# A change to a kernel

A Trainium2 kernel in raw Bass. Each change is traced through the code before it is run; then its result is given, and at the end why.

## The inputs

From the reference program:

~~~python
kernel_name = 'mk_adj_ffn_d2_adj_r2_13e86f'
~~~

The reference program's inputs, by name, type and shape:

~~~text
x: float32 [128, 128, 128]
adj: int32 [128, 128]
L0_gnn_W: float32 [128, 128]
L0_gnn_a: float32 [256, 1]
L0_ffn_gamma: float32 [128]
L0_ffn_beta: float32 [128]
L0_ffn_Wr: float32 [128, 8]
L0_ffn_br: float32 [8]
L0_ffn_W1: float32 [8, 128, 256]
L0_ffn_b1: float32 [8, 256]
L0_ffn_W2: float32 [8, 256, 128]
L0_ffn_b2: float32 [8, 128]
L1_gnn_W: float32 [128, 128]
L1_gnn_a: float32 [256, 1]
L1_ffn_router_w: float32 [32, 128]
L1_ffn_router_b: float32 [32]
L1_ffn_W1: float32 [32, 128, 32]
L1_ffn_b1: float32 [32, 32]
L1_ffn_W2: float32 [32, 32, 128]
L1_ffn_b2: float32 [32, 128]
~~~

## The kernel

This version passes the check below. Parts that the changes do not touch are left out, as marked.

~~~python
from contextlib import ExitStack
import concourse.bass as bass
from concourse import mybir
F32 = mybir.dt.float32
BF16 = mybir.dt.bfloat16
I32 = mybir.dt.int32
U32 = mybir.dt.uint32
ALU = mybir.AluOpType
ACT = mybir.ActivationFunctionType
AX = mybir.AxisListType
P = 128
NGRAPH = 128
G = 4
T = G * P
NG = NGRAPH // G
NTOK = NGRAPH * P
E0, H0 = 8, 256
E1, H1 = 32, 32
EPS = 1e-5
SLOPE = (0.2, 0.01)
MASKED = -(2.0 ** 100)
REGION = NTOK + 2 * P
NB = (E0 * (E0 - 1) // 2, E1)
NTILE = (NTOK // P + NB[0] - 1, NTOK // P + NB[1])
QUADS = NTILE[1] // 4
DUMMY = (NB[0] // 2 * REGION, NB[1] // 2 * REGION)
ROW = 132
WLO, WHI, RS, ID = 128, 129, 130, 131
RA = ROW
NOWHERE = 1 << 20
EW = H0 + 2
PW = 2 * EW
VW = H1 + 1 + P
XW = P + 1
TWOS = [(t, 2) for t in range(0, NTILE[0] - 1, 2)] + [(t, 1) for t in range(NTILE[0] // 2 * 2, NTILE[0])]
OF_TILE = [(j, t - a) for j, (a, k) in enumerate(TWOS) for t in range(a, a + k)]
NX, NS, ND = 7, 10, 4
HALF = NS // 2
BATCH = ([(0, 2), (2, 2)] + [(4 * b, 4) for b in range(1, NG // 4 - 1)] + [(NG - 4, 2), (NG - 2, 2)],
         [(2 * b, 2) for b in range(NG // 2)])
ORDER = [(l * NG + g, k) for l in range(2) for g, k in BATCH[l]]
OF_GROUP = {g + d: b for b, (g, k) in enumerate(ORDER) for d in range(k)}
LAST = {g + k - 1: b for b, (g, k) in enumerate(ORDER)}
def parts(b):
    g, k = ORDER[b]
    i = g % NG + k - 1 + 6
    if k < 4:
        return i, i, i, i + 1
    return (i, i + 1, i + 2, i + 3) if i < NG - 1 else (i, i + 1, i + 1, i + 2)
PART = [[{parts(b)[p]: b for b in range(len(ORDER)) if ORDER[b][0] // NG == l} for p in range(4)] for l in range(2)]
RB = 4 * G
LOGITS = (T - G * E0, T - G * E1)
def program(nc, x, adj, W_0, a_0, gamma, beta, Wr, br, W1_0, b1_0, W2_0, b2_0,
            W_1, a_1, rw, rb, W1_1, b1_1, W2_1, b2_1, out):
    with ExitStack() as ctx:
        def sb(name, shape, dt=F32):
            return ctx.enter_context(nc.sbuf_tensor(name, shape, dt))
        sems = {}
        def sem(name):
            if name not in sems:
                sems[name] = ctx.enter_context(nc.semaphore(name))
            return sems[name]
        def after(eng, name, n, per=1, k=None):
            if n >= 0:
                eng.wait_ge(sem(name), per * n + (per if k is None else k))
        bank = [ctx.enter_context(nc.psum_tensor(f"bank{i}", [P, T], F32)) for i in range(8)]
        TP, XP, HB, SM = bank[0], bank[1], bank[4], bank[7]
        SB, AB = bank[2:4], bank[5:7]
        xs0 = nc.dram_tensor("xs0", [DUMMY[0] + P, ROW], F32, kind="Internal").ap()
        xs1 = nc.dram_tensor("xs1", [DUMMY[1] + P, ROW], F32, kind="Internal").ap()
        xs = (xs0, xs1)
        x2d = nc.dram_tensor("x2d", [NTOK, XW], F32, kind="Internal").ap()
        wpd = nc.dram_tensor("wpd", [NB[0] * P, PW], F32, kind="Internal").ap()
        orow = out.rearrange("g t f -> (g t) f")
        xg = (x.rearrange("(n g) t f -> n t g f", g=G), x2d.rearrange("(n g t) f -> n t g f", g=G, t=P))
        ident = sb("ident", [P, P])
        identb = sb("identb", [P, P], BF16)
        onesb = sb("onesb", [P, P], BF16)
        below = sb("below", [P, P], BF16)
        sel96 = sb("sel96", [96, P], BF16)
        cmat = sb("cmat", [P, P])
        eps = sb("eps", [P, 2, 2 * G])
        eps1 = sb("eps1", [P, G])
        neghalf = sb("neghalf", [P, 2 * G])
        mask = [sb(f"mask{l}", [P, P], BF16) for l in range(2)]
        wraw = [sb(f"wraw{l}", [P, P + 2]) for l in range(2)]
        wcat = [sb(f"wcat{l}", [P, P]) for l in range(2)]
        wa1 = [sb(f"wa1_{l}", [P, P]) for l in range(2)]
        wa2 = [sb(f"wa2_{l}", [P, P]) for l in range(2)]
        gcol = sb("gcol", [P, 1])
        gk = sb("gk", [P, 1])
        bcol = sb("bcol", [P, 1])
        b1row = sb("b1row", [E0 * 2, P])
        b1t = sb("b1t", [E0 * 2, P])
        bdiag = sb("bdiag", [P, E0 * 2, E0 * 2])
        wr_sb = sb("wr_sb", [P, E0])
        wrg = sb("wrg", [P, E0])
        wrc = [sb("wrc0", [P, E0]), sb("wrc1", [P, E1])]
        cl = [sb("cl0", [P, E0]), sb("cl1", [P, E1])]
        brrow = sb("brrow", [P, E0])
        rw_row = sb("rw_row", [E1, P])
        rwT = sb("rwT", [P, E1])
        w1c = sb("w1c", [P, E0, EW])
        w2s = sb("w2s", [P, E0 * H0])
        b2s = sb("b2s", [96, E0, H0], BF16)
        vt = sb("vt", [P, E1, VW])
        revi = sb("revi", [P, E1], I32)
        rev = [sb("rev0", [P, E0]), sb("rev1", [P, E1])]
        iotai = sb("iotai", [P, E1 + 1], I32)
        iota = sb("iota", [P, E1 + 1])
        tcoli = sb("tcoli", [P, 2], I32)
        tcol = sb("tcol", [P, 2])
        regi = sb("regi", [P, E1 // 2], I32)
        regf = sb("regf", [P, E1 // 2])
        first = [sb(f"first{l}", [P, NB[l] // 2, 2]) for l in range(2)]
        sgn = sb("sgn", [P, E1 // 2, 2])
        shift = sb("shift", [P, E1 // 2, 2])
        pad = sb("pad", [P, ROW])
        xb = [sb(f"xb{s}", [P, G, XW]) for s in range(NX)]
        xs_ = sb("xs_", [P, G, P])
        xT = sb("xT", [P, T])
        x1T = sb("x1T", [P, T])
        st = {k: sb(f"st{k}", [P, G, 6]) for k in "AC"}
        mv = sb("mv", [P, 2, G, 2])
        ve = sb("ve", [P, 2 * G])
        hg = [sb(f"hg{s}", [P, T]) for s in range(3)]
        nmax = sb("nmax", [P, G])
        nm = sb("nm", [P, G])
        p1 = sb("p1", [P, G, P])
        p2 = sb("p2", [P, G, P])
        pm = sb("pm", [P, G, P])
        pt = sb("pt", [P, T])
        rsum = sb("rsum", [P, G])
        rinv = [sb(f"rinv{s}", [P, G]) for s in range(3)]
        ee = sb("ee", [P, G, P])
        rl = sb("rl", [P, G, P])
        qq = sb("qq", [P, G, P])
        staged = sb("staged", [P, NS, G, ROW + 1])
        stag = [staged[:, s, :, :] for s in range(NS)]
        lgb = sb("lgb", [P, 2 * G * E1])
        lg = sb("lg", [P, 2 * G * E1])
        la = sb("la", [P, 2 * G * E1])
        lk = sb("lk", [P, 2 * G * E1])
        ma = sb("ma", [P, RB])
        mb = sb("mb", [P, RB])
        k1 = sb("k1", [P, RB])
        k2 = sb("k2", [P, RB])
        sd = sb("sd", [P, RB])
        hd = sb("hd", [P, RB])
        th = sb("th", [P, RB])
        ka = sb("ka", [P, RB])
        kb = sb("kb", [P, RB])
        kc = sb("kc", [P, RB])
        pid = sb("pid", [P, RB])
        oh = sb("oh", [P, RB * NB[0]], BF16)
        base = [sb(f"base{s}", [P, E1]) for s in range(2)]
        pos = sb("pos", [P, RB * NB[0]])
        posoh = sb("posoh", [P, RB * NB[0]])
        dst = [sb(f"dst{s}", [P, RB], U32) for s in range(ND)]
        cnt = sb("cnt", [P, E1])
        cnti = sb("cnti", [P, E1], I32)
        ntsh = sb("ntsh", [P, E1], I32)
        cum = [sb(f"cum{s}", [P, 2 * E1]) for s in range(2)]
        ge = sb("ge", [P, 2, E1])
        gc = sb("gc", [P, 2, E1])
        bk = sb("bk", [P, 2])
        start = sb("start", [P, 2])
        off = sb("off", [P, 2])
        ohb = sb("ohb", [P, 2, E1])
        rb_ = sb("rb_", [P, E1])
        rbs = sb("rbs", [P, 2])
        sgs = sb("sgs", [P, 2])
        ta = sb("ta", [P, 2])
        tb = sb("tb", [P, 2])
        tc = sb("tc", [P, 2])
        td = sb("td", [P, 2])
        fillf = sb("fillf", [P, E1])
        filli = [sb(f"filli{l}", [P, E1], I32) for l in range(2)]
        tabf = [sb(f"tabf{l}", [P, 4, 2]) for l in range(2)]
        tab = [sb(f"tab{l}", [8, P], I32) for l in range(2)]
        hqT = [sb(f"hqT{s}", [H1 + 1, T]) for s in range(2)]
        with ExitStack() as early:
            def raw(name, shape, dt=F32):
                return early.enter_context(nc.sbuf_tensor(name, shape, dt))
            adj_i = raw("adj_i", [P, P], I32)
            adj_f = raw("adj_f", [P, P])
            arow = raw("arow", [P, 2, 2, P])
            wprod = raw("wprod", [P, 2, 2, P])
            w1raw = raw("w1raw", [P, E0 * H0])
            w1g = raw("w1g", [P, E0 * H0])
            b2raw = raw("b2raw", [96, E0 * P])
            b2r = raw("b2r", [96, E0 * P])
            b2h = raw("b2h", [96, E0 * P], BF16)
            v1raw = raw("v1raw", [P, E1 * H1])
        NXI, NW, NO = 20, 6, 10
        with ExitStack() as first_mixture:
            def fm(name, shape):
                return first_mixture.enter_context(nc.sbuf_tensor(name, shape, F32))
            xi = [fm(f"xi{s}", [P, ROW]) for s in range(NXI)]
            wt = [fm(f"wt{s}", [P, PW]) for s in range(NW)]
            xn = [fm(f"xn{s}", [P, P]) for s in range(2)]
            xnT = [fm(f"xnT{s}", [P, P]) for s in range(2)]
            hT = [fm(f"hT{s}", [P, 4, P]) for s in range(2)]
            ya = [fm(f"ya{s}", [P, P]) for s in range(2)]
            ob = fm("ob", [P, NO, XW])
            st2 = [fm(f"st2_{s}", [P, 6]) for s in range(2)]
            mv2 = [fm(f"mv2_{s}", [P, 2, 2]) for s in range(2)]
            ve2 = fm("ve2", [P, 2])
        TX = [bank[0][:, 0:P], bank[1][:, 0:P]]
        HID = [bank[2][:, :].rearrange("p (j s) -> p j s", j=4), bank[3][:, :].rearrange("p (j s) -> p j s", j=4)]
        YB = [bank[4][:, 0:2 * P], bank[5][:, 0:2 * P]]
        NXQ, NOQ, NVQ = 8, 4, 5
        xq = [sb(f"xq{s}", [P, G, ROW]) for s in range(NXQ)]
        xnq = sb("xnq", [P, G, P])
        xnqT = sb("xnqT", [P, T])
        vq = [sb(f"vq{s}", [P, G, VW]) for s in range(NVQ)]
        oq = [sb(f"oq{s}", [P, G, P]) for s in range(NOQ)]
        TQ, HQ, YQ = bank[0], bank[1:3], bank[3:5]
        def numbers(engine, ap, top):
            return nc.values_load_multi_w_load_instructions(
                ap, engines=[engine], min_val=0, max_val=top,
                skip_runtime_bounds_check_because="the table is made from counts of rows")[1]
        def column(engine, l, k, t, top):
            n = min(8, NTILE[l] - t)
            return numbers(engine, tab[l][2 * k + t // P:2 * k + t // P + 1, t % P:t % P + n], top)
        def rows_out(t):
            j = OF_TILE[t][0]
            return sem(f"x2_out{j % 4}"), 16 * sum(TWOS[a][1] for a in range(j % 4, j + 1, 4))
        def g4(t):
            return t[:, :].rearrange("p (g f) -> p g f", g=G)
        block = ctx.enter_context(nc.Block())
        @block.sync
        def _(sp):
            def const(name, dst_, src):
                sp.dma_start(dst_, src).then_inc(sem(name), 16)
            def load(n):
                l, g = divmod(n, NG)
                after(sp, "x1", n - NX)
                sp.dma_start(xb[n % NX][:, :, 0:(P, XW)[l]], xg[l][g]).then_inc(sem(f"x_in{n % NX}"), 16)
            def fills(l, half):
                sp.wait_ge(sem("fill_row"), l + 1)
                for r in numbers(mybir.EngineType.SP, filli[l][0:1, 16 * half:min(16 * half + 16, NB[l])], DUMMY[l] - P):
                    sp.dma_start(xs[l][bass.ds(r, P), :], pad[:, :]).then_inc(sem(f"filled{l}"), 16)
            def scattered(l):
                for s in range(NS):
                    uses = sum(1 for n in range((l + 1) * NG) if n % NS == s)
                    sp.wait_ge(sem(f"scattered{s}"), 16 * G * uses)
                sp.wait_ge(sem(f"filled{l}"), 16 * (NB[l] + 1))
            load(0)
            const("graph_in", adj_i[:, :], adj)
            const("graph_in", wraw[0][:, 0:P], W_0)
            const("graph_in", wraw[1][:, 0:P], W_1)
            for l, a in enumerate((a_0, a_1)):
                const("graph_in", arow[:, l, :, :], a.rearrange("(o k f) u -> o k (f u)", o=1, k=2).broadcast_to([P, 2, P]))
            load(1)
            const("route_in", gcol[:, :], gamma.rearrange("(p u) -> p u", u=1))
            const("route_in", bcol[:, :], beta.rearrange("(p u) -> p u", u=1))
            const("route_in", wr_sb[:, :], Wr)
            const("route_in", brrow[:, :], br.rearrange("(u e) -> u e", u=1).broadcast_to([P, E0]))
            const("route_in", rw_row[:, :], rw)
            const("route_in", cl[1][:, :], rb.rearrange("(u e) -> u e", u=1).broadcast_to([P, E1]))
            const("w1_in", w1raw[:, :].rearrange("p (e h) -> p e h", e=E0), W1_0.rearrange("e d h -> d e h"))
            const("w1_in", b1row[:, :], b1_0.rearrange("e (c p) -> (e c) p", c=2))
            for n in range(2, NX):
                load(n)
            const("w2_in", w2s[:, :].rearrange("p (e c d) -> p (e c) d", e=E0, c=2), W2_0.rearrange("e (c p) d -> p (e c) d", c=2))
            const("b2_in", b2raw[:, :], b2_0.rearrange("(u e) d -> u (e d)", u=1).broadcast_to([96, E0 * P]))
            const("v_in", v1raw[:, :].rearrange("p (e h) -> p e h", e=E1), W1_1.rearrange("e d h -> d e h"))
            sp.wait_ge(sem("vt_zero"), 1)
            const("v2_in", vt[0:H1, :, H1 + 1:VW], W2_1.rearrange("e h d -> h e d"))
            const("v2_in", vt[H1:H1 + 1, :, H1 + 1:VW], b2_1.rearrange("(u e) d -> u e d", u=1))
            sp.dma_start(vt[0:H1, :, H1], b1_1.rearrange("e h -> h e"), allow_slow_non_contiguous=True).then_inc(sem("v2_in"), 16)
            sp.wait_ge(sem("pad"), 2)
            for l in range(2):
                sp.dma_start(xs[l][DUMMY[l]:DUMMY[l] + P, :], pad[:, :]).then_inc(sem(f"filled{l}"), 16)
            pairs = [(a, b) for a in range(E0) for b in range(a + 1, E0)]
            for n in range(NX, NG):
                load(n)
                if n == NX + 1:
                    sp.wait_ge(sem("w1c"), 1)
                    sp.wait_ge(sem("spare"), 4)
                for k in range(max(2 * (n - NX - 1), 0), min(2 * (n - NX - 1) + 2, len(pairs))):
                    for h in range(2):
                        sp.dma_start(wpd[k * P:(k + 1) * P, h * EW:(h + 1) * EW],
                                     w1c[:, pairs[k][h], :]).then_inc(sem("wpd"), 16)
            fills(0, 0)
            scattered(0)
            sp.wait_ge(sem("wpd"), 16 * 2 * len(pairs))
            sp.wait_ge(sem("table"), 1)
            for t in range(NTILE[0]):
                if t >= NXI:
                    sp.wait_ge(*rows_out(t - NXI))
                if t % 8 == 0:
                    row = column(mybir.EngineType.SP, 0, 0, t, DUMMY[0])
                    wrow = column(mybir.EngineType.SP, 0, 1, t, (NB[0] - 1) * P)
                sp.dma_start(xi[t % NXI][:, :], xs0[bass.ds(row[t % 8], P), :]).then_inc(sem(f"xi_in{t % NXI}"), 16)
                after(sp, "gelu", t - NW)
                sp.dma_start(wt[t % NW][:, :], wpd[bass.ds(wrow[t % 8], P), :]).then_inc(sem(f"wt_in{t % NW}"), 16)
            for t in range(NTILE[0] - 7, NTILE[0], 2):
                sp.wait_ge(*rows_out(t))
            for n in range(NG, 2 * NG):
                load(n)
            fills(1, 0)
            scattered(1)
            sp.wait_ge(sem("table"), 2)
            for t in range(NTILE[1]):
                j, q = divmod(t, 4)
                if q == 0 and j >= NXQ:
                    sp.wait_ge(sem(f"stored{(j - NXQ) % NOQ}"), 16 * G * ((j - NXQ) // NOQ + 1))
                if t % 8 == 0:
                    row = column(mybir.EngineType.SP, 1, 0, t, DUMMY[1])
                sp.dma_start(xq[j % NXQ][:, q, :], xs1[bass.ds(row[t % 8], P), :]).then_inc(sem(f"xq_in{j % NXQ}"), 16)
            for s in range(NOQ):
                uses = sum(1 for j in range(QUADS) if j % NOQ == s)
                sp.wait_ge(sem(f"stored{s}"), 16 * G * uses)
        @block.gpsimd
        def _(pool):
            pool.memset(ident[:, :], 0.0).then_inc(sem("zeroed"), 1)
            pool.wait_ge(sem("zeroed"), 1)
            pool.affine_select(out=ident[:, :], in_=ident[:, :], compare_op=ALU.not_equal, fill=1.0, base=0,
                               pattern=[[-1, P]], channel_multiplier=1).then_inc(sem("ident"), 1)
            pool.memset(neghalf[:, :], -0.5)
            for h in range(2):
                pool.memset(eps[:, h, h * G:(h + 1) * G], EPS)
                pool.memset(eps[:, h, (1 - h) * G:(2 - h) * G], EPS * EPS / (1.0 + EPS))
            pool.memset(eps1[:, :], EPS)
            pool.iota(revi[:, :], pattern=[[-1, E1]], base=E1, channel_multiplier=0)
            pool.iota(iotai[:, :], pattern=[[1, E1 + 1]], base=0, channel_multiplier=0)
            pool.iota(tcoli[:, :], pattern=[[P, 2]], base=0, channel_multiplier=1)
            pool.iota(regi[:, :], pattern=[[REGION, E1 // 2]], base=0, channel_multiplier=0).then_inc(sem("iotas"), 1)
            pool.memset(vt[:, :, :], 0.0).then_inc(sem("vt_zero"), 1)
            pool.memset(onesb[:, :], 1.0).then_inc(sem("onesb"), 1)
            pool.memset(pad[:, :], 0.0).then_inc(sem("pad"), 1)
            pool.wait_ge(sem("onesb"), 1)
            pool.affine_select(out=below[:, :], in_=onesb[:, :], compare_op=ALU.is_gt, fill=0.0, base=0,
                               pattern=[[1, P]], channel_multiplier=-1)
            pool.wait_ge(sem("pad"), 1)
            pool.memset(pad[:, ID:ID + 1].bitcast(I32), NOWHERE).then_inc(sem("pad"), 1)
            def spreads(l, i):
                n = l * NG + i
                h = n // HALF % 2
                enters, leaves = l == 0 and i < NG, i >= 5
                if enters:
                    after(pool, "momentsA", n)
                    after(pool, "xn_g", n - 2)
                if leaves:
                    m = n - 5
                    s = m % NS
                    after(pool, "momentsC", m)
                    if m >= NS:
                        pool.wait_ge(sem(f"scattered{s}"), 16 * G * (m // NS))
                after(pool, "rstd", n - 1)
                own = slice(0, 2 * G) if enters and leaves else slice(h * G, (h + 1) * G) if enters else slice((1 - h) * G, (2 - h) * G)
                e = eps[:, h, own] if l == 0 else eps1[:, :]
                pool.tensor_tensor(ve[:, own], mv[:, :, :, :].rearrange("p k g v -> p (k g) v")[:, own, 1], e,
                                   ALU.add).then_inc(sem("var_eps"), 1)
                after(pool, "var_eps", n)
                if enters and leaves:
                    both = staged[:, n % HALF:n % HALF + HALF + 1:HALF, :, RS]
                    (whole, half, row) = both.ap
                    to = bass.AP(tensor=both.tensor, offset=both.offset + (RA - RS) * (1 - h),
                                 ap=[list(whole), [half[0] + (RA - RS) * (2 * h - 1), 2], list(row)])
                    pool.tensor_tensor(to, ve[:, :].rearrange("p (h g) -> p h g", h=2),
                                       neghalf[:, :].rearrange("p (h g) -> p h g", h=2), ALU.pow).then_inc(sem("rstd"), 1)
                else:
                    to = stag[n % NS][:, :, RA] if enters else stag[s][:, :, RS]
                    pool.tensor_tensor(to, ve[:, own], neghalf[:, own], ALU.pow).then_inc(sem("rstd"), 1)
                if leaves:
                    pool.iota(stag[s][:, :, ID].bitcast(I32), pattern=[[P, G]], base=T * (i - 5),
                              channel_multiplier=1).then_inc(sem("ids"), 1)
            def scatter(n, half):
                l, g = divmod(n, NG)
                s, b = n % NS, OF_GROUP[n]
                after(pool, "dst", b)
                after(pool, "ids", n)
                for q in (2 * half, 2 * half + 1):
                    c = (n - ORDER[b][0]) * G + q
                    pool.indirect_dma_start(out=xs[l], out_offset=bass.IndirectOffsetOnAxis(ap=dst[b % ND][:, c:c + 1], axis=0),
                                            in_=stag[s][:, q, 0:ROW], in_offset=None).then_inc(sem(f"scattered{s}"), 16)
            def graph_layer(l):
                leave = {}
                step = 0
                for g, k in BATCH[l]:
                    for d in range(k):
                        step = max(step + 1, parts(OF_GROUP[l * NG + g])[3])
                        leave[step] = g + d
                for i in range(max(leave) + 1):
                    if (0, 5)[l] <= i < NG + 5:
                        spreads(l, i)
                    if i in leave:
                        scatter(l * NG + leave[i], 0)
                        scatter(l * NG + leave[i], 1)
            graph_layer(0)
            for j, (a, k) in enumerate(TWOS):
                after(pool, "ob", a + k - 1)
                after(pool, "x2_rstd", j - 1)
                pool.tensor_tensor(ve2[:, 0:k], mv2[j % 2][:, 0:k, 1], eps[:, 0, 0:k], ALU.add).then_inc(sem("x2_ve"), 1)
                after(pool, "x2_ve", j)
                pool.tensor_tensor(ob[:, a % NO:a % NO + k, P], ve2[:, 0:k], neghalf[:, 0:k], ALU.pow).then_inc(sem("x2_rstd"), 1)
                after(pool, "x2_rstd", j)
                for t in range(a, a + k):
                    pool.indirect_dma_start(out=x2d, out_offset=bass.IndirectOffsetOnAxis(ap=xi[t % NXI][:, ID:ID + 1].bitcast(U32), axis=0),
                                            in_=ob[:, t % NO, :], in_offset=None, bounds_check=NTOK - 1,
                                            oob_is_err=False).then_inc(sem(f"x2_out{j % 4}"), 16)
            graph_layer(1)
            for j in range(QUADS):
                after(pool, "oq", j)
                for q in range(4):
                    pool.indirect_dma_start(out=orow, out_offset=bass.IndirectOffsetOnAxis(
                        ap=xq[j % NXQ][:, q, ID:ID + 1].bitcast(U32), axis=0),
                        in_=oq[j % NOQ][:, q, :], in_offset=None, bounds_check=NTOK - 1,
                        oob_is_err=False).then_inc(sem(f"stored{j % NOQ}"), 16)
        @block.vector
        def _(dve):
            links = [0]
            def link(op):
                op.then_inc(sem("link"), 1)
                links[0] += 1
                dve.wait_ge(sem("link"), links[0])
            def stats(k, n, src):
                l, g = divmod(n, NG)
                if k == "A":
                    after(dve, "var_eps", n - 1)
                else:
                    after(dve, "var_eps", n + 4)
                for q in range(G):
                    last = dve.bn_stats(st[k][:, q, :], src[:, q, 0:P])
                link(last)
                for q in range(G):
                    last = dve.bn_aggr(mv[:, n // HALF % 2, q, :], st[k][:, q, :])
                last.then_inc(sem(f"moments{k}"), 1)
# ... lines 432 to 485 left out
                def e8(t, lo, hi):
                    return t[lo:hi, :].rearrange("p (e d) -> p e d", e=E0)
# ... lines 488 to 514 left out
            def weights(n):
                after(dve, "exps", n)
                after(dve, "pt_ps", n - 1)
                after(dve, "er", n - 3)
                for q in range(G):
                    last = dve.scalar_tensor_tensor(pm[:, q, :], p1[:, q, :], 0.0, p2[:, q, :], ALU.max, ALU.max,
                                                    accum_out=rsum[:, q:q + 1])
                last.then_inc(sem("pm"), 1)
                after(dve, "pm", n)
                dve.reciprocal(rinv[n % 3][:, :], rsum[:, :]).then_inc(sem("rinv"), 1)
            def residual(n):
                l = n // NG
                after(dve, "er", n)
                if n >= NS:
                    dve.wait_ge(sem(f"scattered{n % NS}"), 16 * G * (n // NS))
                to = stag[n % NS][:, :, 0:P]
                if l == 0:
                    link(dve.scalar_tensor_tensor(qq[:, :, :], ee[:, :, :], 1.0, xb[n % NX][:, :, 0:P], ALU.min, ALU.add))
                    dve.tensor_tensor(to, qq[:, :, :], rl[:, :, :], ALU.add).then_inc(sem("x1"), 1)
                else:
                    dve.tensor_tensor(to, xb[n % NX][:, :, 0:P], rl[:, :, :], ALU.add).then_inc(sem("x1"), 1)
            def scores(n):
                l = n // NG
                after(dve, "s_ps", n)
                after(dve, "exps", n - 1)
                link(dve.reduce_max(nmax[:, :], g4(SB[n % 2]), AX.X, negate=True))
                dve.scalar_tensor_tensor(nm[:, :], nmax[:, :], SLOPE[l], nmax[:, :], ALU.mult, ALU.min).then_inc(sem("nm"), 1)
            def ge3(t, k, E):
                return t[:, 0:k * G * E].rearrange("p (g e) -> p g e", e=E)
            def logits(n):
                E = (E0, E1)[n // NG]
                g, k = ORDER[OF_GROUP[n]]
                after(dve, "lg_ps", n)
                after(dve, "rstd", n + 5)
                o = (n - g) * G
                dve.tensor_tensor(ge3(lgb, k, E)[:, o:o + G, :], SM[:, LOGITS[n // NG]:LOGITS[n // NG] + G * E].rearrange("p (g e) -> p g e", g=G),
                                  stag[n % NS][:, :, RS:RS + 1].broadcast_to([P, G, E]), ALU.mult).then_inc(sem("lg"), 1)
            def wide(c, k, E):
                return c[:, 0:k * G].unsqueeze(2).broadcast_to([P, k * G, E])
            def rows(t, k, E):
                return t[:, 0:E].unsqueeze(1).broadcast_to([P, k * G, E])
            def best(src, k, E, r, m, key):
                a, c = ge3(la, k, E), ge3(lk, k, E)
                link(dve.reduce_max(m[:, 0:k * G], src, AX.X))
                link(dve.tensor_tensor(a, src, wide(m, k, E), ALU.is_ge))
                link(dve.tensor_tensor(c, a, rows(r, k, E), ALU.mult))
                link(dve.reduce_max(key[:, 0:k * G], c, AX.X))
            def first0(b, k):
                E = E0
                L = ge3(lg, k, E)
                link(dve.tensor_tensor(L, ge3(lgb, k, E), rows(cl[0], k, E), ALU.add))
                best(L, k, E, rev[0], ma, k1)
            def second0(b, k):
                E = E0
                L = ge3(lg, k, E)
                link(dve.tensor_tensor(ge3(la, k, E), rows(rev[0], k, E), wide(k1, k, E), ALU.is_equal))
                link(dve.scalar_tensor_tensor(L, ge3(la, k, E), -1e38, L, ALU.mult, ALU.add))
                best(L, k, E, rev[0], mb, k2)
# ... lines 573 to 585 left out
            def route1(b, k):
                E = E1
                link(dve.tensor_tensor(ge3(lg, k, E), ge3(lgb, k, E), rows(cl[1], k, E), ALU.add))
                best(ge3(lg, k, E), k, E, rev[1], ma, k1)
                after(dve, "rank_ps", b - 1)
                dve.tensor_tensor(ge3(oh, k, E), rows(rev[1], k, E), wide(k1, k, E), ALU.is_equal).then_inc(sem("oh"), 1)
            def places(b):
                g, k = ORDER[b]
                l, w = g // NG, k * G
                B = NB[l]
# ... lines 596 to 617 left out
            def tile_table(l):
                B = NB[l]
# ... lines 620 to 712 left out
            def scaled(t):
                dve.wait_ge(sem(f"xi_in{t % NXI}"), 16 * (t // NXI + 1))
                after(dve, "xn_ps", t - 2)
                dve.tensor_scalar(xn[t % 2][:, :], xi[t % NXI][:, 0:P], xi[t % NXI][:, RS:RS + 1], None,
                                  ALU.mult).then_inc(sem("xn"), 1)
# ... lines 718 to 749 left out
            for i in range(QUADS + 2):
                j = i
                if j < QUADS:
                    dve.wait_ge(sem(f"xq_in{j % NXQ}"), 16 * 4 * (j // NXQ + 1))
                    after(dve, "xq_ps", j - 1)
                    dve.tensor_tensor(xnq[:, :, :], xq[j % NXQ][:, :, 0:P],
                                      xq[j % NXQ][:, :, RS:RS + 1].broadcast_to([P, G, P]), ALU.mult).then_inc(sem("xnq"), 1)
                j = i - 2
                if j >= 0:
                    after(dve, "yq", j)
                    if j >= NOQ:
                        dve.wait_ge(sem(f"stored{j % NOQ}"), 16 * 4 * (j // NOQ))
                    dve.scalar_tensor_tensor(oq[j % NOQ][:, :, :], YQ[j % 2][:, :].rearrange("p (g f) -> p g f", g=G), 0.0, xq[j % NXQ][:, :, 0:P], ALU.max,
                                             ALU.add).then_inc(sem("oq"), 1)
        @block.scalar
        def _(act):
            act.wait_ge(sem("ident"), 1)
            act.activation(identb[:, :], ident[:, :], ACT.Copy).then_inc(sem("identb"), 1)
            def spare(k):
                after(act, "spare_ps", k)
                if k < 4:
                    act.activation(w1c[:, 2 * k:2 * k + 2, 0:H0], TP[:, :].rearrange("p (e h) -> p e h", e=2),
                                   ACT.Copy).then_inc(sem("spare"), 1)
                else:
                    act.wait_ge(sem("v2_in"), 16 * 3)
                    act.activation(vt[:, (k - 4) * 16:(k - 3) * 16, 0:H1], TP[:, :].rearrange("p (e h) -> p e h", e=16),
                                   ACT.Copy).then_inc(sem("spare"), 1)
            def graph_layer(l):
                for i in range(NG + 8):
# ... lines 779 to 787 left out
                    if 0 <= i - 2 < NG:
# ... lines 789 to 791 left out
                        S = g4(SB[m % 2])
# ... lines 793 to 831 left out
            def fills(l):
                act.wait_ge(sem("fill_row"), l + 1)
                for r in numbers(mybir.EngineType.Activation, filli[l][0:1, 16:NB[l]], DUMMY[l] - P):
                    act.dma_start(xs[l][bass.ds(r, P), :], pad[:, :]).then_inc(sem(f"filled{l}"), 16)
# ... lines 836 to 849 left out
            for i in range(-1, QUADS + 1):
                j = i + 1
                if j < QUADS:
                    if j % 2 == 0:
                        expert = column(mybir.EngineType.Activation, 1, 1, 4 * j, (E1 - 1) * VW)
                    after(act, "yq", j - NVQ)
                    for q in range(4):
                        last = act.activation(vq[j % NVQ][:, q, :], vflat[:, bass.ds(expert[4 * (j % 2) + q], VW)], ACT.Copy)
                    last.then_inc(sem("vq"), 1)
                j = i
# ... lines 860 to 864 left out
                if j >= 0:
                    after(act, "hq_ps", j)
                    after(act, "yq", j - 2)
                    for q in range(4):
                        c = slice(q * P, (q + 1) * P)
                        last = act.activation(hqT[j % 2][0:H1, c], HQ[j % 2][0:H1, c], ACT.Relu, bias=vq[j % NVQ][0:H1, q, H1:H1 + 1])
                    last.then_inc(sem("hqT"), 1)
        @block.tensor
        def _(pe):
# ... lines 874 to 879 left out
            def routing_weights(part):
                if part == 0:
                    pe.wait_ge(sem("route_in"), 16 * 6)
                    pe.transpose(SM[:, 0:E1], rw_row[:, :], ident[0:E1, 0:E1]).then_inc(sem("rwT_ps"), 1)
                    return
                pe.wait_ge(sem("gk"), 1)
                pe.wait_ge(sem("rwT"), 1)
                pe.matmul(SM[:, 0:E0], cmat[:, :], wrg[:, :], start=True, stop=False, skip_group_check=True)
                pe.matmul(SM[:, E0:E0 + E1], cmat[:, :], rwT[:, :], start=False, stop=False, skip_group_check=True)
                pe.matmul(SM[:, E0 + E1:E0 + E1 + E0], bcol[:, 0:1].broadcast_to([P, P]), wr_sb[:, :], start=False, stop=True,
                          skip_group_check=True).then_inc(sem("wrc_ps"), 1)
            def first_bias(part):
                if part == 0:
                    pe.wait_ge(sem("w1_in"), 16 * 2)
                    pe.wait_ge(sem("bdiag"), 1)
                    for k in range(E0 * 2):
                        last = pe.matmul(AB[1][0:E0 * 2, 0:P], bdiag[:, k, :], w1raw[:, k * P:(k + 1) * P], start=(k == 0),
                                         stop=(k == E0 * 2 - 1))
                    last.then_inc(sem("b1_ps"), 1)
                else:
                    pe.wait_ge(sem("b1t"), 1)
                    pe.transpose(AB[1][:, P:P + E0 * 2], b1t[:, :], ident[0:E0 * 2, 0:E0 * 2]).then_inc(sem("b1_ps"), 1)
            def spare(k):
                if k < 4:
                    pe.wait_ge(sem("w1g"), 1)
                    pe.matmul(TP[:, :], cmat[:, :], w1g[:, k * T:(k + 1) * T], start=True, stop=True).then_inc(sem("spare_ps"), 1)
                else:
                    pe.wait_ge(sem("v_in"), 16)
                    pe.matmul(TP[:, :], cmat[:, :], v1raw[:, (k - 4) * T:(k - 3) * T], start=True,
                              stop=True).then_inc(sem("spare_ps"), 1)
            def turn(to, src, done):
                for q in range(G):
                    last = pe.transpose(to[:, q * P:(q + 1) * P], src[:, q, 0:P], ident[:, :])
                last.then_inc(sem(done), 1)
            def graph_layer(l):
                E = (E0, E1)[l]
                B = NB[l]
                for i in range(NG + 8):
                    n = l * NG + i
                    if 0 <= i - 1 < NG:
# ... lines 920 to 933 left out
                        S = SB[m % 2]
# ... lines 935 to 1034 left out
            for i in range(QUADS + 2):
# ... lines 1036 to 1041 left out
                if j >= 0:
                    after(pe, "hqT", j)
                    after(pe, "oq", j - 2)
                    for q in range(4):
                        last = pe.matmul(YQ[j % 2][:, q * P:(q + 1) * P], hqT[j % 2][0:H1 + 1, q * P:(q + 1) * P],
                                         vq[j % NVQ][0:H1 + 1, q, H1 + 1:VW], start=(q == 0), stop=(q == 3),
                                         skip_group_check=True)
                    last.then_inc(sem("yq"), 1)
                j = i
                if j < QUADS:
# ... lines 1052 to 1054 left out
                    for q in range(4):
                        last = pe.matmul(HQ[j % 2][0:H1, q * P:(q + 1) * P], vq[j % NVQ][:, q, 0:H1],
                                         xnqT[:, q * P:(q + 1) * P], start=(q == 0), stop=(q == 3), skip_group_check=True)
                    last.then_inc(sem("hq_ps"), 1)
_INS = ["x", "adj", "L0_gnn_W", "L0_gnn_a", "L0_ffn_gamma", "L0_ffn_beta", "L0_ffn_Wr", "L0_ffn_br", "L0_ffn_W1",
        "L0_ffn_b1", "L0_ffn_W2", "L0_ffn_b2", "L1_gnn_W", "L1_gnn_a", "L1_ffn_router_w", "L1_ffn_router_b",
        "L1_ffn_W1", "L1_ffn_b1", "L1_ffn_W2", "L1_ffn_b2"]
def kernel(**inputs):
# ... lines 1063 to 1067 left out
    for name in _INS:
        a = np.ascontiguousarray(inputs[name])
        arrays[f"in_{name}"] = a
        args.append(nc.dram_tensor(f"in_{name}", a.shape, mybir.dt.from_np(a.dtype), kind="ExternalInput").ap())
    o = nc.dram_tensor("out", [NGRAPH, P, P], F32, kind="ExternalOutput").ap()
# ... lines 1073 to 1076 left out
~~~

## The check

Each version is built for the chip and then run in the instruction-level simulator with its race detector on. The run must end, and the outputs must be finite and agree with the reference within bounds. A version can fail by a data race, a semaphore race, a deadlock, NaN or inf, wrong values, a read of memory that it has not written, or a refusal by the build. The simulator fills memory that was never written with NaN and refuses most reads of bytes that still belong to an earlier tile.

## Change 1, to the kernel above

~~~diff
--- before.py
+++ after.py
@@ -209,7 +209,7 @@
         TX = [bank[0][:, 0:P], bank[1][:, 0:P]]
         HID = [bank[2][:, :].rearrange("p (j s) -> p j s", j=4), bank[3][:, :].rearrange("p (j s) -> p j s", j=4)]
         YB = [bank[4][:, 0:2 * P], bank[5][:, 0:2 * P]]
-        NXQ, NOQ, NVQ = 8, 4, 5
+        NXQ, NOQ, NVQ = 8, 8, 2
         xq = [sb(f"xq{s}", [P, G, ROW]) for s in range(NXQ)]
         xnq = sb("xnq", [P, G, P])
         xnqT = sb("xnqT", [P, T])
~~~

### Trace

1. The only hunk changes `NXQ, NOQ, NVQ = 8, 4, 5` to `8, 8, 2`. NOQ goes 4 to 8: buffers `oq0..oq7`, semaphores `stored0..stored7`, and the indices `j % NOQ` in the SP, Pool and DVE loops of the second mixture. NVQ goes 5 to 2: buffers `vq0`, `vq1`, the indices `j % NVQ` in ACT and PE, and ACT's wait `after(act, "yq", j - NVQ)`. NXQ stays 8.

2. Space. `oq` grows by 4 × 2048 = 8192 bytes per partition. `vq` shrinks by 3 × 4 × 161 × 4 = 7728. The net is +464 bytes. The second-mixture tiles total 16896 + 2048 + 2048 + 5152 + 16384 = 42528 bytes, and the permanent tensors add about 132.7 KB. That makes about 175 KB against roughly 208 KiB usable, so it fits.

3. Does the `stored` accounting hold with eight slots? NTILE[1] = 128 + 32 = 160, so QUADS = 40.
 - Pool increments `stored{j % 8}` four times by 16, so by 64 per quad.
 - DVE at j = 8 waits for `stored0` >= 64 × 1, which is quad 0 complete. At j = 20 it waits for `stored4` >= 128 (quads 4 and 12). At j = 39 it waits for `stored7` >= 64 × 4.
 - SP at j = 8 waits for `stored0` >= 16 × 4 × 1, and at j = 39 for `stored7` >= 256. Quad j cannot store before its own load, so no later quad fills that count.
 - The final SP wait uses 5 uses per slot, 320 each. The counts close.

4. Do the shifted `oq` addresses meet live first-mixture tiles? SP waits for `rows_out` over the last tiles, covering all four `x2_out` semaphores, before loading layer 1. `oq` is written only after layer-1 rows have arrived. No overlap in time results.

5. The `vq` ring. ACT runs `for i in range(-1, QUADS + 1)`. In trip i it first handles j = i + 1: `after(act, "yq", j - NVQ)`, then the four copies into `vq[j % NVQ]`. Later in the same trip comes `hqT`, behind `after(act, "hq_ps", j)`. With NVQ = 2, `vq(i+1)` waits for `yq(i-1)`, a wait for value i. With NVQ = 5 it waited for `yq(i-4)`.

6. Which quad does the `hqT` part serve in trip i? The print shows `j = i`, then lines 860 to 864 are left out, then `if j >= 0:` with no upper bound. The last trip is i = 40. If j were still 40, ACT would wait for `hq_ps` >= 41, while PE increments it only for `j < QUADS`, 40 times. The passing version ends, so j must be lower than i there: at most i - 1, which gives 39 in the last trip and covers every quad. Hence `hqT(i-1)` is issued in trip i, after `vq(i+1)` in program order.

7. The same reasoning applies to PE. Its loop is `range(QUADS + 2)`, its last trip is i = 41, and the YQ part has only `if j >= 0:` with `after(pe, "hqT", j)`. So j is i - 2 there. PE trip i is therefore YQ(i-2), then HQ(i), matching DVE's printed `j = i - 2`.

8. First trips on ACT by hand.
 - i = -1: `vq(0)`, `after(..., -2)` gives no wait.
 - i = 0: `vq(1)`, `after(..., -1)` gives no wait; no `hqT`, since j is negative.
 - i = 1: `vq(2)` needs `yq` >= 1. `hqT(0)` comes only after it in this trip.

9. Who raises `yq` to 1? Only PE's YQ(0) in its trip 2, after `after(pe, "hqT", 0)`, which needs `hqT` >= 1. The only increment of `hqT` is ACT's `last.then_inc(sem("hqT"), 1)`, still behind the blocked wait of trip 1. ACT waits for `yq(0)`, PE waits for `hqT(0)`, and `hqT(0)` sits after ACT's wait. The Trainium skill's architecture overview gives each engine its own instruction stream with semaphores between them, so nothing on ACT passes the waiting instruction. The cycle is closed.

10. Could another engine break the cycle? DVE's `oq(0)` waits for `yq` >= 1 too, and Pool waits for `oq`. Neither increments `yq` or `hqT`. For the old value, `vq(2)` waited for index -3, so no wait existed; in a middle trip i = 20, `vq(21)` waited for `yq(16)`, which needs `hqT(16)` from trip 17. That was free of a cycle, whereas now `vq(21)` would need `yq(19)` and so `hqT(19)` of the same trip.

11. Forecast: the NOQ half is sound and the space fits. The NVQ half makes ACT, PE, DVE and Pool stop at the third `vq` fill in the second mixture, on every schedule and before any reuse of `vq` could race. A deadlock is expected.

Verdict before the run: it deadlocks (chance of passing: 3 in 100).

### Result

The version deadlocked.

~~~text
DeadlockException: Deadlock detected!
simulate(): machine quiescent with 22 timeline(s) still parked — deadlock:
  Core 0: PE waits for ACT, ACT waits for PE.
  Core 0: PE is stuck at I-29709 (Matmult, kernel.py:1056): xnqT (Sem250) is 1 and must be >= 2. ACT I-17170 (Activation, kernel.py:863) would add 1, but comes 9 instructions after I-30999, where ACT is stuck; 38 more instructions would add to it.
  Core 0: ACT is stuck at I-30999 (FusedRegOps, just before kernel.py:857): yq (Sem238) is 0 and must be >= 1. PE I-29723 (Matmult, kernel.py:1046) would add 1, but comes 12 instructions after I-29709, where PE is stuck; 39 more instructions would add to it.
  Core 0: PL is stuck at I-6686 (RegisterMove, just before kernel.py:409): oq (Sem195) is 0 and must be >= 1. DVE I-13290 (TensorScalarPtr, kernel.py:762) would add 1, but DVE is stuck at it; 39 more instructions would add to it.
  Core 0: DVE is stuck at I-13290 (TensorScalarPtr, kernel.py:762): yq (Sem238) is 0 and must be >= 1. PE I-29723 (Matmult, kernel.py:1046) would add 1, but comes 12 instructions 
~~~

## Trying a fix

Step 9 found it. ACT is stuck before 857 wanting `yq` >= 1. PE is stuck at 1056 on `xnqT` >= 2, 12 instructions short of YQ(0). Two slots need both `xnqT(i)` and `hqT(i-1)` ahead of the fill of `vq(i+1)`, so the fill moves last.

~~~diff
--- before.py
+++ after.py
@@ -849,12 +849,4 @@
             vflat = vt[:, :, :].rearrange("p e c -> p (e c)")
             for i in range(-1, QUADS + 1):
-                j = i + 1
-                if j < QUADS:
-                    if j % 2 == 0:
-                        expert = column(mybir.EngineType.Activation, 1, 1, 4 * j, (E1 - 1) * VW)
-                    after(act, "yq", j - NVQ)
-                    for q in range(4):
-                        last = act.activation(vq[j % NVQ][:, q, :], vflat[:, bass.ds(expert[4 * (j % 2) + q], VW)], ACT.Copy)
-                    last.then_inc(sem("vq"), 1)
                 j = i
                 if 0 <= j < QUADS:
@@ -870,4 +862,12 @@
                         last = act.activation(hqT[j % 2][0:H1, c], HQ[j % 2][0:H1, c], ACT.Relu, bias=vq[j % NVQ][0:H1, q, H1:H1 + 1])
                     last.then_inc(sem("hqT"), 1)
+                j = i + 1
+                if j < QUADS:
+                    if j % 2 == 0:
+                        expert = column(mybir.EngineType.Activation, 1, 1, 4 * j, (E1 - 1) * VW)
+                    after(act, "yq", j - NVQ)
+                    for q in range(4):
+                        last = act.activation(vq[j % NVQ][:, q, :], vflat[:, bass.ds(expert[4 * (j % 2) + q], VW)], ACT.Copy)
+                    last.then_inc(sem("vq"), 1)
         @block.tensor
         def _(pe):
~~~

In ACT trip i, `xnqT(i)` and `hqT(i-1)` now precede the wait for `yq(i-1)`. PE can therefore finish HQ(i) and reach YQ(i-1), and the slot's last readers are done when ACT refills it. Space and semaphore counts stay as built. The remaining risk is the left-out lines 860 to 864, which likely hold the `xnqT` part guarded against j = -1 and use nothing from the moved block. Chance of passing: 93 in 100.

The patched version passed the check.

The run confirms that the moved fill ends the deadlock with `NVQ` still at 2 and `NOQ` at 8; the patched version was not run on a chip. The patch cures the fault. It gives up issuing the fill of `vq(i+1)` ahead of `xnqT(i)` and `hqT(i-1)`. Another place to mend is `NVQ` at 3 with the old order, at the price of a third slot; it rests on the order inferred for the left-out lines of ACT and PE. The forecast guessed at lines 860 to 864 and said so.

## Why change 1 failed

A semaphore wait blocks everything behind it in its engine's program order, as the code's separate engine streams show. With two slots, the fill of `vq(2)` waits for `yq(0)`. PE issues that only after the HQ matmuls of quad 1, which wait for `xnqT(1)`, and ACT issues `xnqT(1)` behind that fill. Before the change, five slots left the early fills without a wait, and the later ones waited for quads whose ACT work had been issued in earlier trips, which protected the old order. The Trainium skill's page on debugging hangs lists unsatisfiable semaphore waits as a hang cause, so a chip would hang too (not run).

The trace in hindsight. The forecast of a deadlock was right, and steps 8 and 9 decided it. Step 9 is false where it says "PE waits for `hqT(0)`": PE stops earlier, at the HQ matmul of quad 1, and the `hqT(0)` wait lies beyond that. Steps 6 and 7 inferred the left-out j values. The distance from PE's stop to its `yq` add agrees with the PE order; ACT's `hqT` index stays an inference, with which the pass of the patched version agrees. The "about 132.7 KB" in step 2 was not itemised, but the version was built and simulated, which settles the space doubt.

To carry over. When a ring that one engine refills is made shallower, write out the first trip whose reuse wait becomes real, and check that the awaited increment needs nothing the waiting engine issues later, on every semaphore the other engine passes on the way.
